# A change to a kernel

A Trainium2 kernel in raw Bass. Each change is traced through the code before it is run; then its result is given, and at the end why.

## The inputs

The reference program's inputs, by name, type and shape:

~~~text
L0_attn_a_x: float32 [4, 2048, 256]
L0_attn_a_Wq: float32 [256, 256]
L0_attn_a_bq: float32 [256]
L0_attn_a_Wk: float32 [256, 256]
L0_attn_a_bk: float32 [256]
L0_attn_a_Wv: float32 [256, 256]
L0_attn_a_bv: float32 [256]
L0_attn_a_Wo: float32 [256, 256]
L0_attn_a_bo: float32 [256]
L0_attn_b_W_KQV: float32 [768, 256]
L0_attn_b_W_O: float32 [256, 256]
L0_ffn_scores: float32 [1024, 8]
L0_ffn_expert_weights: float32 [1024, 2]
L0_ffn_expert_indices: int32 [1024, 2]
L0_ffn_w1: float32 [8, 256, 1024]
L0_ffn_w2: float32 [8, 1024, 256]
L0_ffn_bias: float32 [256]
~~~

## The kernel

This version passes the check below. Parts that the changes do not touch are left out, as marked.

~~~python
import itertools
from contextlib import ExitStack
import numpy as np
import concourse.bass as bass
from concourse import mybir
F32 = mybir.dt.float32
F32R = mybir.dt.float32r
BF16 = mybir.dt.bfloat16
I32 = mybir.dt.int32
ALU = mybir.AluOpType
ACT = mybir.ActivationFunctionType
AX_X = mybir.AxisListType.X
P = 128
B, L, D = 4, 2048, 256
H, DH = 16, 16
KD = D // P
TT = L // P
QW = 512
NQ = L // QW
E, FF, TOPK = 8, 1024, 2
FT = 1024
NFT = FT // P
NF = FF // P
ET = 2 * P
# ... lines 25 to 32 stand in the diff
        whole = (FT * TOPK - sum(rests)) // ET
        if whole < 0:
            continue
        small = sum(1 for r in rests if 0 < r <= P)
        worst = max(worst, whole + sum(1 for r in rests if r > P) + max(0, small - NARROW))
    return worst
assert rows_needed() <= WIDE
def tile_order():
    wide, narrow, found = iter(range(WIDE)), iter(range(WIDE, ETILES)), []
    for i in range(ETILES):
        found.append(next(narrow) if i % 3 == 0 and 0 < i <= 3 * NARROW else next(wide))
    return found
TILE = tile_order()
HALVES = [2 if t < WIDE else 1 for t in TILE]
# ... lines 47 to 52 stand in the diff
NEWTON = 3
NORM_FROM = (0, 1, 2, 6, 9, 12, 15, 15)
SPLIT_AT = (0, 1, 2, 5, 6)
# ... lines 56 to 58 left out
NB = 2 * B
PAIRS = H // 2
NG = NB * PAIRS
SLOTS = 3
# ... lines 63 to 65 left out
CH = 4
CW = CH * P
# ... lines 68 to 71 left out
HALF = P // 2
T_POS, T_ZERO, T_ONE, T_SLOPE, T_NEG = 0, 4, 12, 16, 16 + 2 * H
T_ROWS = 16 + 4 * H
STEP = [slot for qt in reversed(range(NQ)) for slot in
# ... lines 76 to 80 left out
STEPS = len(STEP)
assert STEPS == len(UNIT) == 36
HI_UNITS = sum(1 for slot in UNIT if slot[0][0] >= TT // 2)
FIRST_UNITS = list(range(HI_UNITS, STEPS)) + list(range(HI_UNITS))
# ... lines 85 to 88 left out
        at = [n for n, slot in enumerate(STEP) if slot[0][0] == qt]
# ... lines 90 to 102 left out
    for i, steps in enumerate(GROUP):
# ... lines 104 to 115 left out
EX_AFTER = (NG // 2 - 1, NG - 4)
# ... lines 117 to 121 left out
def batch_jobs(beta):
# ... lines 123 to 125 left out
    def rows(f, c, t):
# ... lines 127 to 129 left out
    if f is not None:
        at = [slot_step(k) for k in F_SLOTS]
        for c in range(NQ):
            x0, x1, at = at[0], at[1], at[2:]
            nxt = (f, c + 1) if c + 1 < NQ else (f + 1, 0)
            if nxt[0] < NB:
                out += rows(nxt[0], nxt[1], x1 + 2)
            out += [(x0, ("xt", f, c, 0)), (x0 + 1, ("xs", f, c, 0))]
            out += [(x1, ("xt", f, c, 1)), (x1 + 1, ("xs", f, c, 1)), (x1 + 3, ("cs", f, c, 0))]
# ... lines 139 to 147 left out
    if r is not None:
# ... lines 149 to 151 left out
        for c in range(NQ):
            y_at = [slot_step(k) for k in (Y_SLOTS if f is not None else Y_ALONE)[CH * c:CH * (c + 1)]]
            out += [(max(y_at[0] - 20, free), ("bl", r, c, 0)), (y_at[0] - 10, ("bm", r, c, 0))]
            done = y_at[CH - 1] + 3
            free = done + (13 if routed(r, c) else 2)
            for i in range(CH):
# ... lines 158 to 168 stand in the diff
def routed(r, c):
    return r % B == ROUTED and c < FT // CW
def in_order(timed):
# ... lines 172 to 174 left out
def jobs_of(g):
    steps = [[] for _ in range(STEPS)]
    beta, p = divmod(g, PAIRS)
    for t, job in sorted(batch_jobs(beta), key=lambda x: x[0]):
        assert t < STEPS * PAIRS or beta in (-1, NB)
        if t // STEPS == p:
            steps[t % STEPS].append(job)
    for ly in range(2):
        for i in range(TOPK * NFT):
# ... lines 184 to 197 stand in the diff
    if g == NG - 2:
        for n, c in LAST_ROWS:
            steps[n].append(("zr", LAST, c, 0))
            steps[n + 5].append(("zx", LAST, c, 0))
# ... lines 202 to 209 stand in the diff
    if g + 1 < NG:
        steps[C_HI - 3].insert(0, ("cd", g + 1, 1, 0))
        steps[C_HI].insert(0, ("c", g + 1, 1, 0))
    steps[C_LO - 3].insert(0, ("cd", g, 0, 0))
# ... lines 214 to 220 stand in the diff
             (17, ("zm", 1, 0)), (18, ("zm", 0, 0)), (20, ("zt", 3, 0)), (21, ("zq", 3, 0)), (21, ("zq", 3, 1)), (21, ("zq", 3, 2)), (21, ("zq", 3, 3)), (28, ("z", 3, 0)),
             (28, ("z", 3, 1)), (29, ("za", 3, 0)), (29, ("za", 3, 1)), (28, ("zt", 2, 0)), (30, ("zq", 2, 0)), (30, ("zq", 2, 1)), (30, ("zq", 2, 2)), (30, ("zq", 2, 3)),
# ... lines 223 to 245 left out
def ring_uses():
    seq = [j for j in BEFORE if j[0] in RING_JOBS]
    for g in range(NG):
        for n in range(0, STEPS, CYCLE):
# ... lines 250 to 254 left out
def stack_count(g):
    first = 6 - stack_loads(0) if g % SLOTS == 0 else 3
    return 32 * (first + sum(stack_loads(k) for k in range(g % SLOTS, g + 1, SLOTS)))
LOW_LOADS = 32 * (3 + stack_loads(0))
# ... lines 259 to 269 stand in the diff
    c_d = nc.dram_tensor("maxima", (2, P, 4 * TT // 2), F32, kind="Internal").ap()
    w_d = nc.dram_tensor("next_weights", (2, P, WCOLS), F32, kind="Internal").ap()
    rows_d = nc.dram_tensor("rows_copy", (T_ROWS, L), F32, kind="Internal").ap()
    with ExitStack() as ctx:
        def sb(name, shape, dt=F32):
            return ctx.enter_context(nc.sbuf_tensor(name, shape, dt))
        def sem(name):
            return ctx.enter_context(nc.semaphore(name))
        qs = [sb(f"q_stack{s}", [P, L], F32R) for s in range(SLOTS)]
        ks = [sb(f"k_stack{s}", [P, L], F32R) for s in range(SLOTS)]
        probs = sb("probs", [P, PBUF, 2, QW])
        hid_f = sb("hid_f", [P, NF * ET + 2048])
# ... lines 282 to 296 left out
        xf = sb("xf", [P, CH, D])
        xb = sb("xb", [P, NFT, D])
# ... lines 299 to 317 left out
        r1 = sb("r1", [P, 2, CH])
        half_bits = sb("half_bits", [P, 2, CH], I32)
# ... lines 320 to 325 stand in the diff
        probs_f = probs[:, :, :, :].rearrange("p a b n -> p (a b n)")
        w1_sb = [probs_f[:, FF * k:FF * (k + 1)] for k in range(KD)], \
            [x[:, :, :].rearrange("p k n -> p (k n)") for x in (cs, tmp)]
        w2_sb = [probs_f[:, 2 * FF * (s + 1):2 * FF * (s + 2)].rearrange("p (f d) -> p f d", f=NF) for s in range(2)]
# ... lines 330 to 332 left out
        hid = hid_f[:, 0:NF * ET].rearrange("p (f n) -> p f n", f=NF)
        xs_sb, xsT = (hid_f[:, NF * ET + 1024 * i:NF * ET + 1024 * (i + 1)]
                      .rearrange("p (s c n) -> p s c n", s=2, c=2) for i in range(2))
        picked = hid_f[:, :].rearrange("p (j d) -> p j d", d=D)
        ys_sb = xf[:, :, :].rearrange("p (s c) d -> p s c d", s=2)
# ... lines 338 to 342 left out
        onehot, before, rank, ranks, totals = (table_scratch(E * J * i, E * J).rearrange("p (e j) -> p e j", e=E)
                                               for i in range(5))
        ranks_totals = table_scratch(3 * E * J, 2 * E * J)
        n_of, whole_of, whole_to, rest_of, tiles_of, tiles_to, narrow_of, narrow_to, base_of = \
            (table_scratch(5 * E * J + i * E, E) for i in range(9))
        choice, slot_f, expert_f, ramp = (table_scratch(6 * E * J + i * J, n) for i, n in enumerate((J, J, ETILES, ETILES)))
# ... lines 349 to 354 left out
        def p1_banks(g, n):
            return slice(2 * (n % 2), 2 * (n % 2) + 2)
# ... lines 357 to 362 left out
        z_rl = (rl, xf[:, :, :].rearrange("p (k t) d -> p k (t d)", k=KD))
        EARLY, LATE_ROW = H - 2, DH * (H - 2 - PAIRS)
# ... lines 365 to 385 left out
        next_stored = sem("next_stored")
# ... lines 387 to 409 left out
        xf_ready = sem("xf_ready")
# ... lines 411 to 443 left out
        dve_step = sem("dve_step")
        onehot_ready = sem("onehot_ready")
# ... lines 446 to 453 stand in the diff
        ew1_in = [sem(f"ew1_in{i}") for i in range(2)]
        ew2_in = [sem(f"ew2_in{i}") for i in range(2)]
        h_mm = sem("h_mm")
        gelu_out = sem("gelu_out")
        fy_mm = sem("fy_mm")
        ys_out = sem("ys_out")
        ys_stored = [sem("ys_stored0"), sem("ys_stored1")]
        xb_in = sem("xb_in")
        picked_in = [sem("picked_in0"), sem("picked_in1")]
        mixed = sem("mixed")
        ffn_out = sem("ffn_out")
# ... lines 465 to 470 left out
        def step_width(n):
            return sum(QW - q0 for _, _, q0, _ in STEP[n])
        def groups_to(at):
            g, n = divmod(at, STEPS)
# ... lines 475 to 483 left out
        def without_bias(f, c):
            last = B + ROUTED
            return 0 if f < last else CH * (min(c, FT // CW) if f == last else FT // CW)
        def free_before(g):
            return PLACE[("s", g, 0, 0)]
        def steps_to(w, nth):
            whole = 0 if w else min(nth, WHOLE)
            return NORM_FROM[-1] * whole + 3 * (nth - whole)
        block = ctx.enter_context(nc.Block())
        @block.sync
        def _(sp):
            def rows_of(x, b, c):
                return x[b * L + c * CW:b * L + (c + 1) * CW, :].rearrange("(t p) d -> p t d", p=P)
            sp.dma_start(x_rows(0, 0), rows_of(x_in, 0, 0)).then_inc(x_first_in[0], 16)
# ... lines 498 to 503 stand in the diff
            for dst, src in ((sel[:, :, :, :], sel_in), (mk[:, :, :], mask_in), (id64[:, :], ident64_in),
                             (fb_bc[:, :], fbias), (bo_bc, bo_a), (bv_cols, bv_a), (tri, tri_in), (ramp, ramp_in),
                             (ewt[:, :, :], e_w.rearrange("(t p) k -> p t k", p=P)),
                             (eix[:, :, :], e_idx.rearrange("(t p) k -> p t k", p=P))):
                sp.dma_start(dst, src).then_inc(consts_in, 16)
            sp.dma_start(wo[:, :, :], wo_a.rearrange("(k p) n -> p k n", p=P)).then_inc(wo_in, 16)
            sp.dma_start(rows_d[T_SLOPE:], rows_in_t[T_SLOPE:]).then_inc(rows_copied, 16)
            def load_rows(stack, first, src, done):
                n = src.shape[0] // 2
                for u in range(2):
                    lo = HALF * u + first
                    sp.dma_start(stack[lo:lo + n, :].bitcast(F32), src[n * u:n * (u + 1), :]).then_inc(done, 16)
# ... lines 516 to 521 left out
            def load_first_stack(chunks, done):
# ... lines 523 to 525 left out
                cols = slice(chunks.start * QW, chunks.stop * QW)
                for k in range(6):
                    stack, first, src = stack_piece(0, k)
                    load_rows(stack[:, cols], first, src[:, cols], done)
            def load_stack(g, k):
# ... lines 531 to 537 left out
                if g >= SLOTS and k == 0:
                    for u in range(2):
                        sp.wait_ge(s_mm[u], STEPS * (g - SLOTS + 1))
                if k < 6:
                    stack, first, src = stack_piece(g, k)
# ... lines 543 to 549 left out
            def job(kind, f, c, i):
                ly, b = divmod(f, B)
                if kind == "ld":
# ... lines 553 to 556 left out
                    elif ly:
                        sp.wait_ge(x_done, 16 * (NQ * (f - B) + c + 1))
# ... lines 559 to 569 left out
                elif kind == "st":
# ... lines 571 to 573 left out
                    for j, t in enumerate((pa, pb)):
                        to = parts_d[f % 2, proj, j, half * P:(half + 1) * P, c * QW:(c + 1) * QW]
                        sp.dma_start(to, t[:, at % 2, :].bitcast(F32)).then_inc(parts_st[at % 2], 16)
# ... lines 577 to 581 left out
                elif kind == "c":
                    sp.wait_ge(c_st[c], 16 * (f + 1))
                    src = c_d[c].rearrange("(b u i t) n -> u i t b n", b=4, u=2, i=2)
                    for u in range(2):
                        row = HALF * u + MAX
                        to = qs[f % SLOTS][row:row + 2, c * (L // 2):(c + 1) * (L // 2)].bitcast(F32)
                        sp.dma_start(to.rearrange("i (t b n) -> i t b n", b=4, n=32), src[u]).then_inc(rows_in[c], 16)
# ... lines 589 to 596 left out
                elif kind == "bl":
# ... lines 598 to 604 left out
                    if n:
                        sp.wait_ge(job_mm, JOB_PLACE[("y", (n - 1) // NQ, (n - 1) % NQ, CH - 1)] + 1)
                        sp.wait_ge(x_done, 16 * n)
                        if n % NQ and routed(f, c - 1):
                            sp.wait_ge(xf_ready, CH * (c + (ly * FT // CW)))
                    cols = slice(c * QW, (c + 1) * QW)
                    for k in range(KD):
                        hs = slice(k * PAIRS, (k + 1) * PAIRS)
                        sp.dma_start(o_sb[:, k, :], o_d[f % 2, hs, 0:DH, cols]).then_inc(bk_in, 16)
                        r = r_d[f % 2, hs, cols].rearrange("h (o n) -> h o n", o=1).broadcast_to([PAIRS, DH, QW])
                        sp.dma_start(rl[:, k, :], r).then_inc(bk_in, 16)
                    sp.dma_start(xres, rows_of((x_in, x_a)[ly], b, c)).then_inc(bk_in, 16)
                elif kind == "sl":
                    load_stack(f, c)
                elif kind == "fo":
# ... lines 620 to 629 stand in the diff
                        .then_inc(next_in, 16)
                elif kind == "ws":
                    sp.wait_ge(next_split, KD)
                    for j, w in enumerate((next_high, next_low)):
                        sp.dma_start(w_d[j], w).then_inc(next_stored, 16)
# ... lines 635 to 639 left out
                elif kind == "zs":
                    sp.wait_ge(z_recip, 1)
                    to = r_d[f % 2, 0:EARLY].rearrange("h (a n) -> h a n", n=D)
                    sp.dma_start(to, lr[0:8 * EARLY, :]).then_inc(z_recip_st, 16)
# ... lines 644 to 646 left out
                        sp.wait_ge(qk_split, 2 * (unit_index(f, NQ - 1, CH - 1) + 1))
                        sp.wait_ge(x_done, 16 * NQ * f)
                    sp.dma_start(z_rows[c], rows_of(x_a, b, c)).then_inc(z_rows_in[c], 16)
# ... lines 650 to 656 stand in the diff
                    cols = slice(c * QW, (c + 1) * QW)
                    for k, hs in enumerate((slice(0, PAIRS), slice(PAIRS, EARLY))):
                        n = hs.stop - hs.start
                        sp.dma_start(z_o[c][0:n * DH, k, :], o_d[f % 2, hs, 0:DH, cols]).then_inc(z_in[c], 16)
                        r = r_d[f % 2, hs, cols].rearrange("h (o n) -> h o n", o=1).broadcast_to([n, DH, QW])
# ... lines 662 to 665 left out
                elif kind == "bs":
                    n = NQ * f + c
                    sp.wait_ge(res_out, CH * (n + 1))
                    to = x_raw[c * CW:(c + 1) * CW, :].rearrange("(t p) d -> p t d", p=P) if routed(f, c) else \
                        rows_of((x_a, out)[ly], b, c)
                    sp.dma_start(to, xres).then_inc(x_done, 16)
            def store_o(g, qt):
                e = evac_index(g, qt)
                beta, p = divmod(g, PAIRS)
                sp.wait_ge(acc_out, e + 1)
                for u in range(2):
                    row = o_d[beta % 2, 2 * p + u, :, qt * QW:(qt + 1) * QW].rearrange("r (c n) -> r c n", n=P)
                    for inner in range(2):
                        to = row[:, 1:3, :] if inner else row[:, 0::3, :]
                        tile = 32 * (2 * u + inner)
                        src = acc_sb[tile:tile + DH + 1, e % ACCS, :].rearrange("p (c n) -> p c n", n=P)
                        sp.dma_start(to, src).then_inc(o_st[e % ACCS], 16)
            def expert_at(i):
                return sp.value_load(expert_of[0:1, TILE[i]:TILE[i] + 1], min_val=0, max_val=E - 1)
            def load_w1(to, e, done):
                for k in range(KD):
# ... lines 687 to 704 stand in the diff
                load_w2(w2_sb[0], expert_at(0), ew2_in[0])
                sp.wait_ge(qk_split, 2 * (unit_index(EX_UNITS[ly], NQ - 1, CH - 1) + 1))
                e = expert_at(1)
                load_w1(w1_sb[1], e, ew1_in[1])
                load_w2(w2_sb[1], e, ew2_in[1])
                sp.wait_ge(h_mm, (ly * ETILES + 1) * NF)
                sp.dma_start(xb[:, :, :], x_raw.rearrange("(t p) d -> p t d", p=P)).then_inc(xb_in, 16)
                for i in range(2, ETILES):
# ... lines 713 to 724 stand in the diff
                sp.dma_start(to, xb[:, :, :]).then_inc(ffn_stored, 16)
            def load_constant_rows(s, done):
# ... lines 727 to 731 left out
            for j in AHEAD:
# ... lines 733 to 735 left out
                elif j == ("st", 0, 1, 1):
                    load_first_stack(slice(0, 2), low_in)
# ... lines 738 to 740 left out
            load_first_stack(slice(2, NQ), stack_in[0])
# ... lines 742 to 750 left out
            for g in range(NG):
                if g % PAIRS == 0 and g // PAIRS == B - 1:
                    sp.wait_ge(job_mm, JOB_PLACE[("v", B - 1, NQ - 1, CH - 1)] + 1)
                    sp.wait_ge(next_stored, 32)
# ... lines 755 to 757 left out
                if g % PAIRS == 0 and g // PAIRS == B + 1:
                    sp.wait_ge(job_mm, JOB_PLACE[("y", B - 1, NQ - 1, CH - 1)] + 1)
                    sp.dma_start(wo[:, :, :], wo_b.rearrange("(k p) n -> p k n", p=P)).then_inc(wo_in, 16)
                for n in range(STEPS):
# ... lines 762 to 777 left out
        def _(pool):
# ... lines 779 to 781 left out
            def split(high, low, x, step, nth, out_sem):
                pool.tensor_copy(high, x).then_inc(step, 1)
                pool.wait_ge(step, nth + 1)
# ... lines 785 to 788 left out
            def newton(w, nth, step):
# ... lines 790 to 796 left out
                pool.wait_ge(step, steps_to(w, nth) + 3)
# ... lines 798 to 807 left out
            def job(kind, f, c, i):
# ... lines 809 to 837 left out
                elif kind == "xs":
                    nth = 2 * (NQ * (f - 1) + c) + i
                    pool.wait_ge(ring_used, PLACE[("xt", f, c, i)] + 1)
                    pool.tensor_copy(x_high[:, i, :, :], xT[:, :, :]).then_inc(xs_step, 1)
                    pool.wait_ge(xs_step, nth + 1)
# ... lines 843 to 845 left out
                elif kind == "wp":
                    pool.wait_ge(next_in, 16)
                    cols = slice(3 * D * i, 3 * D * (i + 1))
                    split(next_high[:, cols].bitcast(F32R), next_low[:, cols].bitcast(F32R), next_low[:, cols], next_step, i, next_split)
                elif kind == "bm":
                    n = NQ * f + c
                    pool.wait_ge(bk_in, 80 * (n + 1))
                    for k in range(KD):
                        for h in range(2):
                            cols = slice(D * h, D * (h + 1))
                            pool.tensor_tensor(o_sb[:, k, cols], o_sb[:, k, cols], rl[:, k, cols], ALU.mult)\
                                .then_inc(o_scaled, 1)
                elif kind == "zm":
                    pool.wait_ge(z_in[c], 16 * 4)
                    for k, rows in enumerate((P, LATE_ROW)):
                        pool.tensor_tensor(z_o[c][0:rows, k, :], z_o[c][0:rows, k, :], z_rl[c % 2][0:rows, k, :], ALU.mult)\
                            .then_inc(z_scaled, 1)
                elif kind == "ba":
                    n = CH * (NQ * f + c) + i
                    rows = xres[:, i, :]
                    pool.wait_ge(ring_used, PLACE[("y", f, c, i)] + 1)
                    if ly and routed(f, c):
                        pool.tensor_tensor(rows, rows, y_sb[:, i % 2, :], ALU.add).then_inc(res_out, 1)
                        return
                    pool.tensor_tensor(rows, rows, y_sb[:, i % 2, :], ALU.add).then_inc(res_step, 1)
# ... lines 871 to 896 stand in the diff
            for k in range(KD):
                split(wqkv[:, k, :], wqkv_low[:, k, :], w_first[:, k, :], w_step, k, w_split)
# ... lines 899 to 903 left out
                job(*j)
            for g in range(NG):
# ... lines 906 to 911 stand in the diff
                w, at = step_width(n), STEPS * g + n
                if at >= PBUF:
# ... lines 914 to 926 left out
            def value_evac(g, k):
                if k in GROUP_AT and GROUP_AT[k] in LAST_QT:
                    acc_evac(g, LAST_QT[GROUP_AT[k]])
                if k == 0 and g and g - 1 not in EX_AFTER:
                    acc_evac(g - 1, 0)
            def job(kind, f, c, i):
# ... lines 933 to 935 left out
                ly = f // B
                act.wait_ge(job_mm, JOB_PLACE[(kind, f, c, i)] + 1)
                if kind == "xt":
                    if f:
                        nth = 2 * (NQ * (f - 1) + c) + i
                        if nth:
                            act.wait_ge(xs_split, KD * nth)
                    act.activation(x_turned(f, c, i), ring(at)[:, :].rearrange("p (k n) -> p k n", k=KD),
                                   ACT.Copy).then_inc(ring_used, 1)
                elif kind == "qk":
                    u, j = divmod(i, 2)
                    unit, (half, proj) = unit_index(f, c, u), divmod(u, 2)
# ... lines 948 to 950 left out
                    to = tmp[:, unit % 2, j * D:(j + 1) * D]
                    if ly:
                        act.activation(to, ring(at)[:, 0:D], ACT.Copy, scale=scale).then_inc(ring_used, 1)
# ... lines 954 to 964 left out
            def experts(ly):
                for i in range(ETILES):
                    at = ly * ETILES + i
                    act.wait_ge(xs_turned, at + 1)
                    n = HALVES[i] * P
                    act.activation(xsT[:, i % 2, :, 0:n], ps_r[:, 2, :].rearrange("p (k n) -> p k n", k=KD)[:, :, 0:n], ACT.Copy)\
                        .then_inc(xsT_ready, 1)
                    for f in range(NF):
                        act.wait_ge(h_mm, at * NF + f + 1)
                        if f == 0 and i:
                            act.wait_ge(fy_mm, halves_to(ly, i))
                        act.activation(hid[:, f, 0:n], ps_p[:, f % 4, 0:n], ACT.Gelu).then_inc(gelu_out, 1)
                act.activation(warm[:, :], identf[:, 0:1], ACT.Exp)
# ... lines 978 to 1010 left out
        def _(pe):
# ... lines 1012 to 1068 left out
            def times_v(g, grp):
                beta, p = divmod(g, PAIRS)
                pe.wait_ge(ring_used, PLACE[("s", g, GROUP[grp][-1], 1)] + 1)
                for n in GROUP[grp]:
                    buf = probs[:, (STEPS * g + n) % PBUF, :, :].rearrange("p u (c n) -> p u c n", n=P)
                    for qt, kb, q0, col in STEP[n]:
# ... lines 1075 to 1078 left out
                        for u in range(2):
                            for inner in range(2):
# ... lines 1081 to 1083 left out
                                to = [c - 1 if inner else c // 3 for c in chunks]
# ... lines 1085 to 1090 left out
            def job(kind, f, c, i):
# ... lines 1092 to 1116 left out
                to = ring(at)
# ... lines 1118 to 1134 left out
                elif kind == "v":
                    w, j, rows = slice(2 * D, 3 * D), i // 2, slice(i % 2 * P, (i % 2 + 1) * P)
                    for k in range(KD):
# ... lines 1138 to 1141 left out
                        pe.matmul(to[:, 0:D], x_high[:, j, k, rows], wqkv[:, k, w], start=(k == 0), stop=False)
                        pe.matmul(to[:, 0:D], x_high[:, j, k, rows], wqkv_low[:, k, w], start=False, stop=False)
                        mm = pe.matmul(to[:, 0:D], x_low[:, j, k, rows], wqkv[:, k, w], start=False, stop=(k == KD - 1))
                elif kind == "y":
                    for k in range(KD):
                        mm = pe.matmul(to[:, 0:D], o_sb[:, k, i * P:(i + 1) * P], wo[:, k, :],
                                       start=(k == 0), stop=(k == KD - 1))
                mm.then_inc(job_mm, 1)
            def value_slot(g, k):
                if k in GROUP_AT:
                    times_v(g, GROUP_AT[k])
                elif k == 0 and g and g - 1 not in EX_AFTER:
                    times_v(g - 1, GROUPS - 1)
            def last_sums(c):
                e = evac_index(NG - 1, c)
                pe.wait_ge(acc_out, e + 1)
                pe.wait_ge(p1_used, STEPS * NG)
# ... lines 1159 to 1168 left out
            def last_y(c, i):
# ... lines 1170 to 1175 left out
                    pe.wait_ge(z_out, n - 1 if n < 6 else n - 2)
                for k in range(KD):
                    mm = pe.matmul(last_bank(n), z_o[c][:, k, i * P:(i + 1) * P], wo[:, k, :], start=(k == 0),
# ... lines 1179 to 1185 stand in the diff
                                          xs_sb[:, i % 2, c, k * P:(k + 1) * P], identf[:, :])
                mm.then_inc(xs_turned, 1)
            def experts(ly):
                g = EX_AFTER[ly]
                pe.wait_ge(ring_used, free_before(g + 1))
                pe.wait_ge(p1_used, STEPS * (g + 2))
                turn_slots(ly, 0)
                for i in range(ETILES):
                    at = ly * ETILES + i
                    if i == 0:
                        pe.wait_ge(w1_first_in, 32 * (ly + 1))
                    else:
                        pe.wait_ge(ew1_in[i % 2], 32 * (ly * ((ETILES - i % 2) // 2) + (i - 1) // 2 + 1))
                    pe.wait_ge(xsT_ready, at + 1)
                    n = HALVES[i] * P
                    for f in range(NF):
                        if at * NF + f >= 4:
                            pe.wait_ge(gelu_out, at * NF + f - 3)
                        for k in range(KD):
                            w = w1_sb[i % 2] if i else w1_first
                            mm = pe.matmul(ps_p[:, f % 4, 0:n], w[k][:, f * P:(f + 1) * P], xsT[:, i % 2, k, 0:n],
                                           start=(k == 0), stop=(k == KD - 1))
                        mm.then_inc(h_mm, 1)
                    if i + 1 < ETILES:
                        turn_slots(ly, i + 1)
                    if at:
                        pe.wait_ge(ys_out, halves_to(ly, i))
                    pe.wait_ge(ew2_in[i % 2], 16 * (ly * ((ETILES + 1 - i % 2) // 2) + i // 2 + 1))
                    for c in range(HALVES[i]):
                        for f in range(NF):
                            if c == 0:
                                pe.wait_ge(gelu_out, at * NF + f + 1)
                            mm = pe.matmul(y_bank[c], hid[:, f, c * P:(c + 1) * P], w2_sb[i % 2][:, f, :],
                                           start=(f == 0), stop=(f == NF - 1))
                        mm.then_inc(fy_mm, 1)
                pe.wait_ge(ys_out, halves_to(ly, ETILES))
# ... lines 1222 to 1292 left out
        def _(dve):
            dve.memset(part_max[:, :, :, :], LOWEST).then_inc(part_max_set, 1)
            def norm(part, w, nth, x, to, step, out_sem):
# ... lines 1296 to 1302 left out
                rows = (2 * (part % 2), 2 * (part % 2) + 1)
                if part < 2:
                    for t in rows:
# ... lines 1306 to 1309 left out
                if part == 2:
# ... lines 1311 to 1314 left out
                    ordered(dve.tensor_scalar(half_bits[:, w, :], v.bitcast(I32), 1, None, ALU.arith_shift_right))
                    dve.tensor_scalar(r.bitcast(I32), half_bits[:, w, :], -1.0, float(0x5F3759DF), ALU.mult, ALU.add)\
                        .then_inc(step, 1)
                elif part < NEWTON + 3:
# ... lines 1319 to 1321 left out
                else:
                    for t in rows:
                        dve.tensor_scalar(to[:, t, :], x[:, t, :], mv[:, w, t, 0:1], r0[:, w, t:t + 1],
                                          ALU.subtract, ALU.mult).then_inc(out_sem, 1)
            def norm_split(part, w, nth, x, to, step, out_sem):
                at = steps_to(w, nth)
                if part < 2:
                    for t in (2 * part, 2 * part + 1):
                        mm = dve.bn_stats(stats[:, w, t, :], x[:, t, :])
                    mm.then_inc(step, 1)
                elif part == 2:
# ... lines 1333 to 1336 left out
                else:
                    dve.wait_ge(root_ready[w], nth + 1 - (0 if w else WHOLE))
                    for t in (2 * part - 6, 2 * part - 5):
                        dve.tensor_scalar(to[:, t, :], x[:, t, :], mv[:, w, t, 0:1], r0[:, w, t:t + 1],
                                          ALU.subtract, ALU.mult).then_inc(out_sem, 1)
# ... lines 1342 to 1348 stand in the diff
            def job(kind, f, c, i):
                if kind == "ln":
                    nth = NQ * f + c
                    if i == 0:
                        dve.wait_ge(xl_in if f else x_first_in[c], 16 * (nth + 1 - NQ) if f else 16)
                    (norm if nth < WHOLE else norm_split)(i, 0, nth, x_rows(f, c), x_rows(f, c), ln_step, xn_ready)
# ... lines 1355 to 1358 left out
                elif kind == "fn":
                    nth = f // B * (FT // CW) + c
# ... lines 1361 to 1370 stand in the diff
                elif kind == "zc":
                    dve.wait_ge(z_sums, 16)
# ... lines 1373 to 1383 left out
                elif kind == "zx":
                    dve.wait_ge(z_rows_in[c], 16)
                    dve.tensor_tensor(z_rows[c], z_rows[c],
                                      fb_bc[:, :].rearrange("p (t d) -> p t d", t=1).broadcast_to([P, CH, D]), ALU.add)\
# ... lines 1388 to 1394 left out
            def unit(g, n):
# ... lines 1396 to 1398 left out
                for qb, kc, w, col in UNIT[n]:
                    mm = dve.tensor_reduce(part_max[:, :, qb, kc], ps_p[:, p1_banks(g, n), col:col + w], AX_X, ALU.max)
                mm.then_inc(p1_used, 1)
                if n + 1 in (HI_UNITS, STEPS):
                    hi = n + 1 == HI_UNITS
                    nth = 2 * g + (hi == (g == 0))
                    cols = slice(TT // 2 * hi, TT // 2 * (hi + 1))
# ... lines 1406 to 1408 left out
                    dve.wait_ge(m_ready, nth + 1)
                    if g:
                        dve.wait_ge(c_ready, max(nth - 1, 2))
                    a, b = (cp[:, int(hi), :, k, :] for k in range(2))
                    dve.tensor_copy(a, negmax[:, :, cols]).then_inc(c_first, 1)
                    dve.wait_ge(c_first, nth + 1)
                    dve.tensor_tensor(b, negmax[:, :, cols], a.bitcast(F32), ALU.subtract).then_inc(c_second, 1)
                    dve.wait_ge(c_second, nth + 1)
# ... lines 1417 to 1420 left out
            def routing_table():
# ... lines 1422 to 1458 left out
                def over_tiles(x):
                    return x.rearrange("p (e o) -> p e o", o=1).broadcast_to([P, E, J])
# ... lines 1461 to 1467 left out
                dve.tensor_copy(slot_of[:, :], slot_f).then_inc(table_ready, 1)
                yield from done(dve.memset(expert_f, 0.0))
                for e in range(E):
                    for cols, to in ((slice(0, WIDE), tiles_to), (slice(WIDE, ETILES), narrow_to)):
                        mm = dve.scalar_tensor_tensor(out=expert_f[:, cols], in0=ramp[:, cols], scalar=to[:, e:e + 1],
# ... lines 1473 to 1491 left out
            def experts(ly):
                for i in range(ETILES):
                    s, at = i % 2, ly * ETILES + i
# ... lines 1495 to 1501 stand in the diff
                        for t in range(NFT):
                            dve.tensor_tensor(xb[:, t, :], xb[:, t, :], fb_bc[:, :], ALU.add).then_inc(mixed, 1)
# ... lines 1504 to 1506 left out
            for g in range(NG):
                for n in range(STEPS):
# ... lines 1509 to 1514 left out
                if g in EX_AFTER:
                    experts(EX_AFTER.index(g))
            for kind, c, i in LAST_ORDER:
                job(kind, LAST, c, i)
def kernel(**inputs):
# ... lines 1520 to 1523 left out
    g = {k: np.asarray(v) for k, v in inputs.items()}
    x = np.roll(g["L0_attn_a_x"], ROUTED, axis=0).reshape(B * L, D)
    w_a = np.concatenate([g["L0_attn_a_Wq"].T, g["L0_attn_a_Wk"].T, g["L0_attn_a_Wv"].T], axis=1)
    kqv = g["L0_attn_b_W_KQV"]
    w_b = np.concatenate([kqv[D:2 * D].T, kqv[0:D].T, kqv[2 * D:].T], axis=1)
    bqk = np.stack([g["L0_attn_a_bq"].reshape(KD, P).T, g["L0_attn_a_bk"].reshape(KD, P).T], axis=1)
    bv = np.broadcast_to(g["L0_attn_a_bv"].reshape(KD, P).T[:, :, None], (P, KD, P))
    pos = np.arange(L, dtype=np.float32)
    inv = (1.0 / np.float32(10000.0) ** (np.arange(0, DH, 2, dtype=np.float32) / np.float32(DH))).astype(np.float32)
    freqs = (pos[:, None] * inv[None, :]).astype(np.float32)
    feat = np.arange(P) % DH
    cos_t = np.cos(freqs).astype(np.float32)[:, feat // 2].T
    sin_t = (np.sin(freqs).astype(np.float32)[:, feat // 2] * np.where(feat % 2, 1, -1)).T.astype(np.float32)
    slopes = np.power(np.float32(2.0), (np.float32(-8.0) * np.arange(1, H + 1, dtype=np.float32) / np.float32(H)))
    slopes = slopes.astype(np.float32)
    head = (slopes.view(np.uint32) & np.uint32(0xFFFFF000)).view(np.float32)
    cut = np.stack([head, (slopes - head).astype(np.float32)], axis=1)
    table = np.zeros((T_ROWS, L), np.float32)
    table[T_POS:T_POS + 4] = pos - L // 2
# ... lines 1543 to 1545 left out
    eye = np.eye(P, dtype=np.float32)
    r, c = np.arange(HALF)[:, None], np.arange(P)[None, :]
    quarters = [np.where(r + HALF * i > c, MASKED, 0.0) for i in range(2)] + \
               [np.where(c > r + HALF * i, MASKED, 0.0) for i in range(2)]
    masks = np.tile(np.stack(quarters, axis=1), (2, 1, 1))
    by_tile = eye.reshape(P, 2, 2, 2 * DH)
# ... lines 1552 to 1557 stand in the diff
        "x_in": x, "w_a": w_a, "wo_a": g["L0_attn_a_Wo"].T, "bqk_a": bqk, "bv_a": bv,
        "bo_a": rows(g["L0_attn_a_bo"]), "w_b": w_b, "wo_b": g["L0_attn_b_W_O"].T, "cos_t": cos_t, "sin_t": sin_t,
        "rows_in_t": table, "ident_in": eye, "sel_in": sel, "mask_in": masks.astype(bf),
        "ident64_in": np.tile(np.eye(HALF), (2, 1)).astype(bf),
# ... lines 1562 to 1567 stand in the diff
    nc = bacc.Bacc("TRN2", target_bir_lowering=False, num_devices=1)
    aps, maps = {}, {}
    for name, a in arrays.items():
        a = np.ascontiguousarray(a)
        maps[name + "_dram"] = a
        aps[name] = nc.dram_tensor(name + "_dram", a.shape, mybir.dt.from_np(a.dtype), kind="ExternalInput").ap()
    aps["out"] = nc.dram_tensor("out_dram", (B * L, D), F32, kind="ExternalOutput").ap()
    build(nc, **aps)
    res = run(nc, [maps], core_ids=[0])
    return np.roll(res.results[0]["out_dram"].reshape(B, L, D), -ROUTED, axis=0)
~~~

## The check

Each version is built for the chip and then run in the instruction-level simulator with its race detector on. The run must end, and the outputs must be finite and agree with the reference within bounds. A version can fail by a data race, a semaphore race, a deadlock, NaN or inf, wrong values, a read of memory that it has not written, or a refusal by the build. The simulator fills memory that was never written with NaN and refuses most reads of bytes that still belong to an earlier tile.

## Change 1, to the kernel above

~~~diff
--- before.py
+++ after.py
@@ -25,8 +25,7 @@
 WIDE, NARROW = 11, 4
 ETILES = WIDE + NARROW
 ROW_SLOTS = WIDE * ET + NARROW * P
-ZERO_PIECES = ROW_SLOTS // ET
-assert ROW_SLOTS % ET == 0
+SLOT_CHUNKS = ROW_SLOTS // P
 def rows_needed():
     worst = 0
     for rests in itertools.combinations_with_replacement((0, 1, P, P + 1, ET - 1), E):
@@ -47,6 +46,8 @@
 FIRST_SLOT = [t * ET if t < WIDE else WIDE * ET + (t - WIDE) * P for t in TILE]
 def halves_to(ly, i):
     return ly * sum(HALVES) + sum(HALVES[:i])
+def halves_at(s, ly, i):
+    return ly * sum(HALVES[s::2]) + sum(HALVES[s:i:2])
 J = NFT * TOPK
 ROUTED = 2
 EPS = 1e-5
@@ -158,11 +159,10 @@
                 out += [(y_at[i], ("y", r, c, i)), (y_at[i] + 2, ("ba", r, c, i))]
             if routed(r, c):
                 out += [(done + 2 * at, ("fn", r, c, i)) for i, at in enumerate(SPLIT_AT)] + [(done + 5, ("fp", r, c, 0))]
-                out += [(done + 14 + SCATTER_GAP[r // B] * i, ("fs", r, c, i)) for i in range(CH * TOPK)]
+                out += [(done + 13, ("xn", r, c, 0))]
             out += [(done + 1, ("bs", r, c, 0))]
     return out
 RECIP_PARTS = 2
-SCATTER_GAP = (5, 3)
 WCOLS = KD * 3 * D
 TURN = [(("qk", 0), ("qk", 1), ("v", 0), ("qk", 2), ("v", 1), ("qk", 3), ("v", 2), ("v", 3))] * (NQ - 1) + \
        [(("qk", 0), ("qk", 1), ("v", 0), ("qk", 2), ("v", 1), ("qk", 3), ("v", 2), ("v", 3))]
@@ -184,14 +184,15 @@
             at = MIX_STEP + CYCLE * i
             if g == EX_AFTER[ly] + 1 + at // STEPS:
                 steps[at % STEPS].append(("fm", ly, 0, i))
-        for i in range(TOPK * NFT):
-            at = GATHER_STEP + 4 * i
+        for i in range(TOPK * PICKED_PIECES):
+            at = PICKED_STEP + 4 * i
             if g == EX_AFTER[ly] + 1 + at // STEPS:
-                steps[at % STEPS].append(("fg", ly, 0, i))
+                steps[at % STEPS].append(("fl", ly, 0, i))
     if g == EX_AFTER[0] + 3:
         steps[34].append(("fo", 0, 0, 0))
     if g == EX_AFTER[0] or g == EX_AFTER[1]:
         steps[FETCH_STEP].append(("xw", EX_AFTER.index(g), 0, 0))
+        steps[STEPS - 6].append(("xg", EX_AFTER.index(g), 0, 0))
     if g == NG - 1:
         for n, job in LAST_JOBS:
             steps[n].append(job)
@@ -202,8 +203,11 @@
     for at, kind, i in NEXT_WEIGHTS:
         if g == at // STEPS:
             steps[at % STEPS].append((kind, B, 0, i))
-    if 1 <= g <= ZERO_PIECES:
-        steps[20].append(("xz", 0, 0, g - 1))
+    for i in range(J):
+        if g == TOKENS_FROM + i // 4:
+            steps[5 + 9 * (i % 4)].append(("ti", 0, 0, i))
+    if g == TOKENS_FROM + J // 4:
+        steps[20].append(("tl", 0, 0, 0))
     if g + 2 < NG:
         for k in range(stack_loads(g + 2)):
             steps[min(3 + 3 * k, 24) if (g + 2) % PAIRS else 18 + 2 * k].append(("sl", g + 2, k, 0))
@@ -214,7 +218,8 @@
     steps[C_LO].insert(0, ("c", g, 0, 0))
     return steps
 NEXT_WEIGHTS = ((2 * STEPS + 30, "wl", 0), (3 * STEPS + 10, "wp", 0), (3 * STEPS + 22, "wp", 1), (4 * STEPS + 30, "ws", 0))
-GATHER_STEP, MIX_STEP, FETCH_STEP = 3, 41, 12
+TOKENS_FROM = 9
+PICKED_STEP, PICKED_PIECES, MIX_STEP, FETCH_STEP = 5, 4, 41, 12
 LAST_ROWS = ((8, 3), (14, 2), (20, 1), (26, 0))
 LAST_JOBS = ((4, ("zl", 0, 0)), (6, ("zc", 0, 0)), (6, ("zs", 0, 0)), (7, ("zb", 3, 0)), (9, ("zb", 2, 0)),
              (10, ("zm", 3, 0)), (13, ("zb", 1, 0)), (13, ("zm", 2, 0)), (31, ("fo", 0, 0)), (16, ("zb", 0, 0)),
@@ -259,11 +264,12 @@
 def unit_place(g, n):
     return STEPS * g + (n if g else FIRST_UNITS.index(n))
 def build(nc, x_in, w_a, wo_a, bqk_a, bv_a, bo_a, w_b, wo_b, tri_in, ramp_in, cos_t, sin_t, rows_in_t,
-          ident_in, sel_in, mask_in, ident64_in, e_w, e_idx, w1, w2, fbias, out):
+          ident_in, sel_in, mask_in, ident64_in, e_w, e_idx, w1, w2, fbias, token_in, no_token_in, out):
     x_a = nc.dram_tensor("x_after_a", (B * L, D), F32, kind="Internal").ap()
     x_raw = nc.dram_tensor("x_before_ffn", (FT, D), F32, kind="Internal").ap()
-    xs = nc.dram_tensor("rows_by_expert", (ROW_SLOTS, D), F32, kind="Internal").ap()
-    ys = nc.dram_tensor("ffn_by_expert", (ROW_SLOTS, D), F32, kind="Internal").ap()
+    xn_d = nc.dram_tensor("normed_rows", (FT, D), F32, kind="Internal").ap()
+    ys = nc.dram_tensor("ffn_by_token", (FT * TOPK + P, D), F32, kind="Internal").ap()
+    token_d = nc.dram_tensor("token_of_slot", (ROW_SLOTS, 2), I32, kind="Internal").ap()
     parts_d = nc.dram_tensor("parts", (2, 2, 2, D, L), F32, kind="Internal").ap()
     o_d = nc.dram_tensor("o_sums", (2, H, DH + 1, L), F32, kind="Internal").ap()
     r_d = nc.dram_tensor("recips", (2, H, L), F32, kind="Internal").ap()
@@ -320,6 +326,8 @@
         ewt = sb("ewt", [P, NFT, TOPK])
         eix = sb("eix", [P, NFT, TOPK], I32)
         slot_of = sb("slot_of", [P, J], I32)
+        token_id = sb("token_id", [P, J, 2], I32)
+        token_of = sb("token_of", [P, SLOT_CHUNKS, 2], I32)
         expert_of = sb("expert_of", [P, ETILES], I32)
         o_sb, rl, xres_f = bk[:, 0, :, :], bk[:, 1, :, :], bk[:, 2, :, :]
         xres = xres_f.rearrange("p k n -> p (k n)").rearrange("p (t d) -> p t d", d=D)
@@ -446,8 +454,11 @@
         ranks_mm = sem("ranks_mm")
         ranks_out = sem("ranks_out")
         table_ready = sem("table_ready")
-        xs_zeroed = sem("xs_zeroed")
-        xs_scattered = sem("xs_scattered")
+        no_tokens = sem("no_tokens")
+        token_ids_in = sem("token_ids_in")
+        tokens_set = sem("tokens_set")
+        token_of_in = sem("token_of_in")
+        xn_stored = sem("xn_stored")
         xs_in = [sem("xs_in0"), sem("xs_in1")]
         xs_turned = sem("xs_turned")
         xsT_ready = sem("xsT_ready")
@@ -498,6 +509,8 @@
             sp.dma_start(identf[:, :], ident_in).then_inc(early_in, 16)
             sp.dma_start(bqk[:, :, :], bqk_a).then_inc(early_in, 16)
             sp.dma_start(w_first, w_a.rearrange("(k p) n -> p k n", p=P)).then_inc(weights_in, 16)
+            sp.dma_start(token_id[:, :, :], token_in).then_inc(token_ids_in, 16)
+            sp.dma_start(token_d, no_token_in).then_inc(no_tokens, 16)
             sp.dma_start(rows_d[0:T_SLOPE], rows_in_t[0:T_SLOPE]).then_inc(first_rows_copied, 16)
             for c in range(1, NQ):
                 sp.dma_start(x_rows(0, c), rows_of(x_in, 0, c)).then_inc(x_first_in[c], 16)
@@ -620,10 +633,23 @@
                     store_mixed(ly)
                 elif kind == "xw":
                     first_rows(f)
-                elif kind == "xz":
-                    to = xs[i * ET:(i + 1) * ET, :].rearrange("(a b) d -> a (b d)", b=L // D)
-                    zero = rows_in_t[T_ZERO:T_ZERO + 1, :]
-                    sp.dma_start(to, zero.broadcast_to([ET * D // L, L])).then_inc(xs_zeroed, 16)
+                elif kind == "xn":
+                    nth = ly * (FT // CW) + c
+                    sp.wait_ge(xf_ready, CH * (nth + 1))
+                    to = xn_d[c * CW:(c + 1) * CW, :].rearrange("(t p) d -> p t d", p=P)
+                    sp.dma_start(to, xf[:, :, :]).then_inc(xn_stored, 16)
+                elif kind == "tl":
+                    sp.wait_ge(tokens_set, 16 * J)
+                    sp.dma_start(token_of[:, :, :], token_d.rearrange("(c p) n -> p c n", p=P)).then_inc(token_of_in, 16)
+                elif kind == "fl":
+                    if i == 0:
+                        for j in range(2):
+                            sp.wait_ge(ys_stored[j], 16 * halves_at(j, f + 1, 0))
+                        sp.wait_ge(fy_mm, halves_to(f, ETILES))
+                    k, part = divmod(i, PICKED_PIECES)
+                    tiles = slice(part * NFT // PICKED_PIECES, (part + 1) * NFT // PICKED_PIECES)
+                    rows = ys[k * FT:(k + 1) * FT, :].rearrange("(t p) d -> p t d", p=P)
+                    sp.dma_start(picked[:, k::TOPK, :][:, tiles, :], rows[:, tiles, :]).then_inc(picked_in[k], 16)
                 elif kind == "wl":
                     sp.wait_ge(job_mm, JOB_PLACE[BESIDE_JOBS[-1]] + 1)
                     sp.dma_start(next_low.rearrange("p (k n) -> p k n", k=KD), w_b.rearrange("(k p) n -> p k n", p=P))\
@@ -650,7 +676,7 @@
                 elif kind == "zb":
                     if c == NQ - 1:
                         for j in range(2):
-                            sp.wait_ge(ys_stored[j], 32 * ((ETILES + 1 - j) // 2))
+                            sp.wait_ge(ys_stored[j], 16 * halves_at(j, 2, 0))
                         sp.wait_ge(z_recip_st, 16)
                     elif c < 2:
                         sp.wait_ge(z_scaled, KD * (NQ - c - 2))
@@ -687,18 +713,10 @@
                     sp.dma_start(to[k], w1[bass.ds(e, 1), k * P:(k + 1) * P, :].rearrange("o p f -> p (o f)")).then_inc(done, 16)
             def load_w2(to, e, done):
                 sp.dma_start(to, w2[bass.ds(e, 1), :, :].rearrange("o (f p) d -> p (o f) d", p=P)).then_inc(done, 16)
-            def slots(x, i):
-                return x[FIRST_SLOT[i]:FIRST_SLOT[i] + HALVES[i] * P, :].rearrange("(c p) d -> p c d", p=P)
-            def store_ys(ly, i):
-                sp.wait_ge(ys_out, halves_to(ly, i + 1))
-                sp.dma_start(slots(ys, i), ys_sb[:, i % 2, 0:HALVES[i], :]).then_inc(ys_stored[i % 2], 16)
             def first_rows(ly):
                 sp.wait_ge(table_ready, 2)
-                sp.wait_ge(xs_scattered, 16 * J * (ly + 1))
                 if ly:
                     sp.wait_ge(ffn_stored, 16)
-                for i in range(2):
-                    sp.dma_start(xs_sb[:, i, 0:HALVES[i], :], slots(xs, i)).then_inc(xs_in[i], 16)
                 load_w1(w1_first, expert_at(0), w1_first_in)
             def experts(ly):
                 sp.wait_ge(pv_mm, GROUPS * (EX_AFTER[ly] + 1))
@@ -713,12 +731,8 @@
                     sp.wait_ge(h_mm, (ly * ETILES + i - 1) * NF)
                     e = expert_at(i)
                     load_w1(w1_sb[i % 2], e, ew1_in[i % 2])
-                    sp.dma_start(xs_sb[:, i % 2, 0:HALVES[i], :], slots(xs, i)).then_inc(xs_in[i % 2], 16)
                     sp.wait_ge(fy_mm, halves_to(ly, i - 1))
                     load_w2(w2_sb[i % 2], e, ew2_in[i % 2])
-                    store_ys(ly, i - 2)
-                store_ys(ly, ETILES - 2)
-                store_ys(ly, ETILES - 1)
             def store_mixed(ly):
                 sp.wait_ge(ffn_out, (ly + 1) * NFT)
                 to = (x_a, out)[ly][ROUTED * L:ROUTED * L + FT, :].rearrange("(t p) d -> p t d", p=P)
@@ -871,26 +885,41 @@
                     pool.wait_ge(res_step, n + 1 - without_bias(f, c))
                     bias = fb_bc if ly else bo_r if routed(f, c) else bo_f
                     pool.tensor_tensor(rows, rows, bias[:, :], ALU.add).then_inc(res_out, 1)
-                elif kind == "fg":
-                    gather(f, i)
-                elif kind == "fs":
-                    nth = ly * (FT // CW) + c
-                    if nth == 0:
-                        pool.wait_ge(xs_zeroed, 16 * ZERO_PIECES)
+                elif kind == "ti":
+                    if i == 0:
                         pool.wait_ge(table_ready, 2)
-                    pool.wait_ge(xf_ready, CH * (nth + 1))
-                    j = c * CH * TOPK + i
-                    pool.indirect_dma_start(xs[:, :], bass.IndirectOffsetOnAxis(ap=slot_of[:, j:j + 1], axis=0),
-                                            xf[:, i // TOPK, :], None).then_inc(xs_scattered, 16)
-            def gather(ly, i):
-                if i == 0:
-                    for s in range(2):
-                        pool.wait_ge(ys_stored[s], 16 * ((ETILES + 1 - s) // 2) * (ly + 1))
-                    pool.wait_ge(fy_mm, halves_to(ly, ETILES))
-                j = i % NFT * TOPK + i // NFT
-                pool.indirect_dma_start(picked[:, j, :], None, ys[:, :],
-                                        bass.IndirectOffsetOnAxis(ap=slot_of[:, j:j + 1], axis=0))\
-                    .then_inc(picked_in[j % TOPK], 16)
+                        pool.wait_ge(token_ids_in, 16)
+                        pool.wait_ge(no_tokens, 16)
+                    pool.indirect_dma_start(token_d[:, :], bass.IndirectOffsetOnAxis(ap=slot_of[:, i:i + 1], axis=0),
+                                            token_id[:, i, :], None).then_inc(tokens_set, 16)
+                elif kind == "xg":
+                    pool.wait_ge(token_of_in, 16)
+                    pool.wait_ge(xn_stored, 16 * (FT // CW) * (f + 1))
+                    if f:
+                        pool.wait_ge(ffn_out, NFT)
+                    else:
+                        pool.wait_ge(next_stored, 32)
+                    for i in range(2):
+                        gather_rows(i)
+            def gather_rows(i):
+                for h in range(HALVES[i]):
+                    at = FIRST_SLOT[i] // P + h
+                    pool.indirect_dma_start(xs_sb[:, i % 2, h, :], None, xn_d[:, :],
+                                            bass.IndirectOffsetOnAxis(ap=token_of[:, at, 1:2], axis=0)).then_inc(xs_in[i % 2], 16)
+            def experts(ly):
+                for i in range(ETILES):
+                    if i + 2 < ETILES:
+                        pool.wait_ge(h_mm, (ly * ETILES + i + 1) * NF)
+                        gather_rows(i + 2)
+                    for h in range(HALVES[i]):
+                        at = FIRST_SLOT[i] // P + h
+                        pool.wait_ge(ys_out, halves_to(ly, i) + h + 1)
+                        if h:
+                            pool.wait_ge(ys_stored[i % 2], 16 * (halves_at(i % 2, ly, i) + h))
+                        elif i:
+                            pool.wait_ge(ys_stored[(i - 1) % 2], 16 * halves_at((i - 1) % 2, ly, i))
+                        pool.indirect_dma_start(ys[:, :], bass.IndirectOffsetOnAxis(ap=token_of[:, at, 0:1], axis=0),
+                                                ys_sb[:, i % 2, h, :], None).then_inc(ys_stored[i % 2], 16)
             for j in AHEAD:
                 job(*j)
             pool.wait_ge(weights_in, 16)
@@ -906,6 +935,8 @@
                 for n in range(STEPS):
                     for j in JOBS[g][n]:
                         job(*j)
+                if g in EX_AFTER:
+                    experts(EX_AFTER.index(g))
         @block.scalar
         def _(act):
             def exp_block(g, n, u):
@@ -1179,7 +1210,7 @@
                                    stop=(k == KD - 1))
                 mm.then_inc(z_mm, 1)
             def turn_slots(ly, i):
-                pe.wait_ge(xs_in[i % 2], 16 * (ly * ((ETILES + 1 - i % 2) // 2) + i // 2 + 1))
+                pe.wait_ge(xs_in[i % 2], 16 * halves_at(i % 2, ly, i + 1))
                 for k in range(KD):
                     for c in range(HALVES[i]):
                         mm = pe.transpose(ps_r[:, 2, k * ET + c * P:k * ET + (c + 1) * P],
@@ -1342,7 +1373,7 @@
             def mix(ly, i):
                 k, t = divmod(i, NFT)
                 if t == 0:
-                    dve.wait_ge(picked_in[k], 16 * NFT * (ly + 1))
+                    dve.wait_ge(picked_in[k], 16 * PICKED_PIECES * (ly + 1))
                 dve.wait_ge(mixed, (ly * TOPK + k) * NFT + t + 1)
                 dve.scalar_tensor_tensor(out=xb[:, t, :], in0=picked[:, t * TOPK + k, :], scalar=ewt[:, t, k:k + 1],
                                          in1=xb[:, t, :], op0=ALU.mult, op1=ALU.add).then_inc((mixed, ffn_out)[k], 1)
@@ -1361,10 +1392,10 @@
                     if i == 0:
                         dve.wait_ge(res_out, CH * (NQ * f + c + 1))
                         if nth:
-                            dve.wait_ge(xs_scattered, 16 * CH * TOPK * nth)
+                            dve.wait_ge(xn_stored, 16 * nth)
                         if nth == FT // CW:
                             for j in range(2):
-                                dve.wait_ge(ys_stored[j], 16 * ((ETILES + 1 - j) // 2))
+                                dve.wait_ge(ys_stored[j], 16 * halves_at(j, 1, 0))
                     norm_split(i, 1, nth, xres, xf, f_ln_step, xf_ready)
                 elif kind == "fm":
                     mix(f, i)
@@ -1495,7 +1526,7 @@
                     for c in range(HALVES[i]):
                         dve.wait_ge(fy_mm, halves_to(ly, i) + c + 1)
                         if c == 0 and at >= 2:
-                            dve.wait_ge(ys_stored[s], 16 * (ly * ((ETILES + 1 - s) // 2) + i // 2))
+                            dve.wait_ge(ys_stored[s], 16 * halves_at(s, ly, i))
                         dve.tensor_copy(ys_sb[:, s, c, :], y_bank[c]).then_inc(ys_out, 1)
                     if i == 1:
                         dve.wait_ge(xb_in, 16 * (ly + 1))
@@ -1552,6 +1583,8 @@
     moved = [by_tile[:, :, i, 0:DH].reshape(P, 2 * DH) for i in range(2)]
     summed = [np.repeat(by_tile[:, :, i, DH], DH, axis=1) for i in range(2)]
     sel = np.stack([np.stack(moved, axis=1), np.stack(summed, axis=1)], axis=1)
+    col = np.arange(J)[None, :]
+    token = col % TOPK * FT + col // TOPK * P + np.arange(P)[:, None]
     def rows(v):
         return np.ascontiguousarray(np.broadcast_to(v[None, :], (P, D)))
     arrays = {
@@ -1562,6 +1595,8 @@
         "tri_in": np.triu(eye * 0 + 1, 1).astype(np.float32),
         "ramp_in": np.ascontiguousarray(np.broadcast_to(
             np.concatenate([np.arange(WIDE), np.arange(NARROW)]).astype(np.float32), (P, ETILES))),
+        "token_in": np.stack([token, token % FT], axis=2).astype(np.int32),
+        "no_token_in": np.tile(np.array([[FT * TOPK, 0]], np.int32), (ROW_SLOTS, 1)),
         "e_w": g["L0_ffn_expert_weights"], "e_idx": g["L0_ffn_expert_indices"],
         "w1": g["L0_ffn_w1"], "w2": g["L0_ffn_w2"], "fbias": rows(g["L0_ffn_bias"]),
     }
~~~

### Trace

1. Hunks in order.
- Constants: `ZERO_PIECES` goes; `SLOT_CHUNKS = ROW_SLOTS // P` arrives, and `halves_at(s, ly, i)` counts halves by parity.
- Jobs: `fs` becomes one `xn`; `fg` becomes `fl`; `xz` goes; `xg`, `ti`, `tl` arrive.
- DRAM: `xs` goes; `xn_d`, `token_d` arrive; `ys` becomes 2048 + 128 rows in token order.
- SBUF: `token_id` (128 bytes per partition) and `token_of` (208 bytes).
- Semaphores: two go, five arrive.
- SP: loads `token_id`, fills `token_d`, stores normed rows, loads `picked`; drops slot loads and `store_ys`.
- Pool: scatters tokens, gathers `xs_sb`, scatters `ys_sb`, and has its own `experts`.
- PE and DVE: counts on `xs_in`, `ys_stored`, `xn_stored`, `picked_in`.
- Host: `token_in`, `no_token_in`.

2. Sizes. ETILES = 15, ROW_SLOTS = 11·256 + 4·128 = 3328, SLOT_CHUNKS = 26. `tile_order` puts narrow tiles at i = 3, 6, 9, 12, so HALVES sum to 26. Even positions hold 0, 2, …, 14: eight tiles, two narrow, 14 halves. Odd ones hold seven tiles, two narrow, 12 halves. Growth in SBUF is 336 bytes; the total cannot be formed from the printed lines.

3. Do the token numbers match the read back? j = t·2 + k gives `col % TOPK * FT + col // TOPK * P + p` = k·1024 + 128t + p. `fl` reads `ys[k * FT:(k + 1) * FT]` as `(t p)` into `picked[:, k::TOPK, :]`, position 2t + k. `mix` reads `picked[:, t * TOPK + k, :]` with `ewt[:, t, k:k+1]`. Column 1, `token % FT`, is the row of `xn_d`. They agree.

4. Is everything read first written? `token_d` is wholly filled by `no_token_in` with [2048, 0], and `ti` waits `no_tokens` 16. `tl` waits `tokens_set` 16·16 = 256, all 16 scatters, before loading `token_of`. Empty slots gather `xn_d` row 0, which is finite, and scatter to row 2048. All 2048 real `ys` rows have a slot and are written; rows from 2048 on are never read.

5. Empty slots repeat index 2048 within one scatter. The Trainium skill asks for unique indices within one indirect scatter, since only one writer's data lands. Here the repeated row is a dump that no line reads, and real indices are unique, so the results do not depend on it.

6. Can two scatters race on that dump row? Tile 0: h=0 waits `ys_out` 1; h=1 waits `ys_stored[0]` ≥ 16·(0+1). Tile 1: h=0 waits `ys_stored[0]` ≥ 16·halves_at(0,0,1) = 32; h=1 waits `ys_stored[1]` ≥ 16. Tile 4 after narrow tile 3: `ys_stored[1]` ≥ 16·(2+1) = 48. Tile 14 waits `ys_stored[1]` ≥ 16·12 = 192. Every scatter follows the full count of the one before. For layer 1, i = 0 has no direct wait, but DVE waits both parities, `halves_at(j, 1, 0)`, before `fn`, and its later `ys_out` reaches Pool. Serial increments also leave no ambiguous partial count.

7. `xs_in`: two gathers of a wide tile share one semaphore. PE waits for 16·halves_at(i%2, ly, i+1): tile 0 waits 32, tile 2 waits 64, tile 14 waits 224, layer 1 tile 0 waits 224 + 32. These are full totals. Could tile i+2's gathers fill the count early, or overwrite `xs_sb` under a transpose? Pool issues them after `h_mm` ≥ (ly·15 + i + 1)·NF; those matmuls need tile i's `xsT`, hence its transposes. Ordered.

8. `xf` passes from `xn` to the next norm and to `ys_sb`. `fn` nth = 1 waits `xn_stored` 16; nth = 2 waits 32 and all of layer 0's `ys_stored`; nth = 3 waits 48. Removing `xs_scattered` leaves the first `ys_sb` copy: DVE waits `fy_mm`, which follows PE's transposes, `xs_in`, and Pool's `xn_stored` ≥ 16·2·(f+1). Layer 1's overwrite of `xn_d` follows layer 0's last scatter through the same `fn` waits.

9. `hid_f` holds `hid`, `xs_sb`, `xsT` and `picked`: 2048 + 2048 = 4096 words, 16·256. `xg` at layer 1 waits `ffn_out` 8, so the mixes have read `picked`. At layer 0 it waits `next_stored` 32. `fl` waits every `ys_stored` and `fy_mm` ≥ halves_to(f, 15), so PE has finished with `hid` and the transposes before `picked` is written.

10. `fl` counts: i = 0..7, k = i // 4, two tiles per piece; `picked_in[k]` gains 64 per layer, and `mix` waits 16·4·(ly+1). Steps 5..33 fit in 36. Correct.

11. Does Pool's blocking loop deadlock? At tile i Pool waits for tile i's `h_mm`, gathers i+2, then waits `ys_out` of tile i. PE needs tile i+1's gather before it multiplies tile i by w2; that gather was issued one Pool iteration earlier (tiles 0, 1 by `xg`). DVE's copy of tile i waits `ys_stored` of the same parity through i−2, already issued. At i = 13, 14 no gather is left. No cycle.

12. Removed SP waits: `store_ys` made SP wait for `ys_out` through tile 14. Now SP ends after `fy_mm` ≥ halves_to(ly, 13). Of the later SP writes printed here, `fl` has its own wait, layer 1's `load_w1(w1_first…)` waits `ffn_stored`, stack loads wait `s_mm`. Could a later SP write hit `cs`, which is `w1_sb[1]` for tile 13? The body of job `cs` is left out. `first_rows` also lost `xs_scattered`, but SP's own earlier `xn` waits `xf_ready`.

13. `ti` now waits `table_ready` 2 at group 9. Where DVE advances `routing_table` is left out, so whether it finishes without later Pool work is not shown. `token_ids_in` and `no_tokens` are issued at SP's start.

14. Legality: the indirect transfers and their offset APs are issued from Pool, as the Trainium skill assigns; no PSUM operand or cast is involved. The `[P, 2]` token rows are int32 on both sides.

15. Weighing: no printed line yields a certain fault. The riskiest new access is the scatter into the shared dump row of `ys`, closed by `pool.wait_ge(ys_stored[(i - 1) % 2], 16 * halves_at((i - 1) % 2, ly, i))`. The remaining doubt is the routing table's schedule and SP's earlier exit from `experts`. The forecast is a pass.

Verdict before the run: it passes the check (chance of passing: 77 in 100).

### Result

The version passed the check. It also gave the right result on a Trainium2 chip.

## Why change 1 passed

A near version failed with a data race:

~~~text
RaceCondition: Single-core race (core 0)
WRITE(ffn_by_token) without proper synchronization with prior op WRITE(ffn_by_token) that updates ys_stored0 to 32, but this WRITE only waited on ys_stored0 >= 0. Both are SDMA packets (numbered per (queue, engine) ring, over the whole run, in the order their producers registered them): prior is packet #23 on SWDGE queue 0 (qPoolDynamic) engine 15; current is packets on SWDGE queue 0 (qPoolDynamic) engines 14,15 (#26 on engine 0): one is a single packet on engine 15 and the other is sprayed over several engines, of which that one is not known to move, alone, the bytes both touch, so no ring po [cut]
[cut]
~~~

From that version to this one:

~~~diff
--- before.py
+++ after.py
@@ -915,4 +915,8 @@
                         at = FIRST_SLOT[i] // P + h
                         pool.wait_ge(ys_out, halves_to(ly, i) + h + 1)
+                        if h:
+                            pool.wait_ge(ys_stored[i % 2], 16 * (halves_at(i % 2, ly, i) + h))
+                        elif i:
+                            pool.wait_ge(ys_stored[(i - 1) % 2], 16 * halves_at((i - 1) % 2, ly, i))
                         pool.indirect_dma_start(ys[:, :], bass.IndirectOffsetOnAxis(ap=token_of[:, at, 0:1], axis=0),
                                                 ys_sb[:, i % 2, h, :], None).then_inc(ys_stored[i % 2], 16)
~~~

Padding slots make this fragile. `no_token_in` fills `token_d` with [2048, 0], so every unused slot scatters its row into `ys` row 2048, while each real row has a single slot. Two scatters of one layer can therefore meet only in that dump row. Issuing both from Pool does not order them: the Trainium skill states that a shared queue or engine does not order a DMA's write after an earlier DMA's write, and that the completion semaphore is what orders them.

The added lines make each scatter wait for the one before. Half 1 of a wide tile waits on its own parity's count. A tile's first half waits for `16 * halves_at((i - 1) % 2, ly, i)` on the other parity, which is `ys_stored[0]` ≥ 32 for tile 1. Layer 1's tile 0 has no such wait; DVE's `fn` wait on both parities covers it through `ys_out`.

Without these lines the near version failed. The prior write "updates ys_stored0 to 32", which is tile 0's second half, and the current one "only waited on ys_stored0 >= 0". The message does not name the current write, but its packet numbers point to tile 1's second half. Counted from 0, with one packet per engine for each printed Pool transfer (16 of `ti`, four gathers of `xg`, two for tile 2), tile 0's halves are #22 and #23, tile 3's gather is #24, and tile 1's halves are #25 and #26. The two writes overlap in row 2048, and the repair's wait at tile 1's first half, earlier in Pool's order, covers the second half too. `fl` reads only rows 0 to 2047, so harm to the output is not evident from the code. The near version on a chip: not run.

The trace in hindsight. Step 6 decided it: it located the dump row shared between scatters and recounted the waits that chain them, 16, 32, 48 and 192, which agree with HALVES (14 even and 12 odd halves). The near version's message confirms that the suspicion was real before those lines existed. Steps 12 and 13 left doubts on unprinted lines, SP's earlier exit from `experts` and the schedule of `routing_table`; the pass settles them for the simulated run, and the correct chip run shows no harm there. Step 5's duplicates inside one scatter were accepted by the checker, and their data is never read.

To carry over. When contiguous stores become indirect scatters whose padding shares a dump row, check that each scatter is ordered after the full completion count of the previous one, by its own wait or through another engine's, across parity semaphores too, since one queue does not order their writes.
